# A change to a kernel

A Trainium2 kernel in Tile. Each change is traced through the code before it is run; then its result is given, and at the end why.

## The inputs

From the reference program:

~~~python
kernel_name = 'mk_xattn_ffn_d2_seqx_r4_153a5c'
~~~

The reference program's inputs, by name, type and shape:

~~~text
x: float32 [2, 1024, 256]
ctx_768: float32 [2, 77, 192]
L0_xattn_w_q: float32 [256, 256]
L0_xattn_b_q: float32 [256]
L0_xattn_w_k: float32 [192, 256]
L0_xattn_b_k: float32 [256]
L0_xattn_w_v: float32 [192, 256]
L0_xattn_b_v: float32 [256]
L0_xattn_w_o: float32 [256, 256]
L0_xattn_b_o: float32 [256]
L0_ffn_router_w: float32 [8, 256]
L0_ffn_router_b: float32 [8]
L0_ffn_w1: float32 [8, 256, 1024]
L0_ffn_b1: float32 [8, 1024]
L0_ffn_w2: float32 [8, 1024, 256]
L0_ffn_b2: float32 [8, 256]
L0_ffn_gamma: float32 [256]
L0_ffn_beta: float32 [256]
L1_xattn_ln1_g: float32 [256]
L1_xattn_ln1_b: float32 [256]
L1_xattn_ln2_g: float32 [192]
L1_xattn_ln2_b: float32 [192]
L1_xattn_Wq: float32 [256, 256]
L1_xattn_bq: float32 [256]
L1_xattn_Wk: float32 [192, 256]
L1_xattn_bk: float32 [256]
L1_xattn_Wv: float32 [192, 256]
L1_xattn_bv: float32 [256]
L1_xattn_Wo: float32 [256, 256]
L1_xattn_bo: float32 [256]
L1_ffn_tile_sigs: float32 [8, 32]
L1_ffn_W: float32 [8, 256, 256]
L1_ffn_b: float32 [8, 256]
~~~

## The kernel

This version passes the check below.

~~~python
import math
from contextlib import ExitStack
import concourse.bass as bass
import concourse.tile as tile
from concourse import mybir
from concourse._compat import with_exitstack
from concourse.masks import make_identity
F32 = mybir.dt.float32
AF = mybir.ActivationFunctionType
ALU = mybir.AluOpType
AX = mybir.AxisListType
PSUM = bass.MemoryType.PSUM
P = 128
B, S, D = 2, 1024, 256
L, DC = 77, 192
H, HD = 16, 16
F = 1024
NT, NP = 8, 32
CH = 512
NI = CH // P
NC = B * S // CH
KC = D // P
CK = DC // 2
EPS = 1e-5
C_BQ, C_BK, C_B1, C_G1, C_BE1, C_BQ1, C_BK1, C_BV1, C_G2, C_BE2, C_MASK, C_RANK, N_COL = (
    0, 2, 4, 12, 14, 16, 18, 20, 22, 24, 26, 30, 38,
)
R_BO, R_B2, R_GAMMA, R_BETA, R_BO1, R_BV, N_ROW = range(7)
@with_exitstack
def tile_blocks(ctx: ExitStack, tc: tile.TileContext, a: dict, out: bass.AP):
    nc = tc.nc
    const = ctx.enter_context(tc.tile_pool(name="const", bufs=1))
    work = ctx.enter_context(tc.tile_pool(name="work", bufs=2))
    ps1 = ctx.enter_context(tc.tile_pool(name="ps1", bufs=4, space=PSUM))
    ps2 = ctx.enter_context(tc.tile_pool(name="ps2", bufs=2, space=PSUM))
    def bank(name):
        return ps1.tile([P, 512], F32, tag="bank", name=name)
    def load(name, shape, src, eng=nc.sync):
        t = const.tile(shape, F32, tag=name, name=name)
        eng.dma_start(t, src)
        return t
    def rows_of(w):
        return w.rearrange("(k p) n -> p k n", p=P)
    cx = load("cx", [L, B, DC], a["ctx"].rearrange("b l d -> l b d"))
    x_in = a["x"].rearrange("b s d -> (b s) d").rearrange("(c i p) d -> c p i d", p=P, i=NI)
    xs = [load("x_0", [P, NI, D], x_in[0], nc.scalar)]
    cols = load("cols", [P, N_COL], a["cols"])
    wk = load("wk", [CK, 2, D], a["wk"].rearrange("(k p) n -> p k n", p=CK))
    wv = load("wv", [CK, 2, D], a["wv"].rearrange("(k p) n -> p k n", p=CK))
    rows = load("rows", [P, N_ROW, D], a["rows"].partition_broadcast(P), nc.gpsimd)
    wq = load("wq", [P, KC, D], rows_of(a["wq"]), nc.scalar)
    wo = load("wo", [P, KC, D], rows_of(a["wo"]))
    xs.append(load("x_1", [P, NI, D], x_in[1]))
    w1 = load("w1", [P, KC, F], rows_of(a["w1"][0]))
    w2 = load("w2", [P, F // P, D], rows_of(a["w2"][0]))
    xs += [load(f"x_{c}", [P, NI, D], x_in[c]) for c in range(2, NC)]
    wk1 = load("wk1", [CK, 2, D], a["wk1"].rearrange("(k p) n -> p k n", p=CK))
    wv1 = load("wv1", [CK, 2, D], a["wv1"].rearrange("(k p) n -> p k n", p=CK))
    wqT = load("wqT", [P, KC, D], rows_of(a["wqT"]))
    wo1 = load("wo1", [P, KC, D], rows_of(a["wo1"]))
    sigT = load("sigT", [NP, NT], a["sigT"])
    peT = load("peT", [NP, S], a["peT"])
    bT = load("bT", [NT, D], a["b"])
    wT = load("wT", [P, KC, NT, D], a["wT"].rearrange("(k p) t n -> p k t n", p=P))
    def col(i, p=P):
        return cols[:p, i : i + 1]
    ident = const.tile([P, P], F32, tag="ident", name="ident")
    make_identity(nc, ident)
    mhalf = const.tile([P, NI], F32, tag="mhalf", name="mhalf")
    nc.gpsimd.memset(mhalf, -0.5)
    ones = const.tile([1, P], F32, tag="ones", name="ones")
    nc.gpsimd.memset(ones, 1.0)
    def normed(x, n, d, name, p=P, twice=False):
        st = work.tile([P, NI, nc.vector.BN_STATS_DIM], F32, tag="st", name=f"st_{name}")
        mv = work.tile([P, NI, nc.vector.BN_AGGR_DIM], F32, tag="mv", name=f"mv_{name}")
        rs = work.tile([P, NI], F32, tag="rs", name=f"rs_{name}")
        for i in range(n):
            nc.vector.bn_stats(st[:p, i, :], x[:p, i, :])
            nc.vector.bn_aggr(mv[:p, i, :], st[:p, i, :])
        nc.vector.tensor_scalar(
            rs[:p, :n], mv[:p, :n, 1],
            1.0 + EPS if twice else 1.0, EPS * EPS if twice else EPS, ALU.mult, ALU.add,
        )
        nc.gpsimd.tensor_tensor(rs[:p, :n], rs[:p, :n], mhalf[:p, :n], ALU.pow)
        y = work.tile([P, NI, D], F32, tag="xn", name=f"n_{name}", bufs=3)
        for i in range(n):
            nc.vector.tensor_scalar(
                y[:p, i, :d], x[:p, i, :], mv[:p, i, 0:1], rs[:p, i : i + 1],
                ALU.subtract, ALU.mult,
            )
        return y
    def transposed(x, name):
        y = work.tile([P, KC, CH], F32, tag="xT", name=f"xT_{name}")
        for k in range(KC):
            ps = bank(f"ps_xT_{name}_{k}")
            for i in range(NI):
                nc.tensor.transpose(
                    ps[:, i * P : (i + 1) * P], x[:, i, k * P : (k + 1) * P], ident
                )
            nc.scalar.copy(y[:, k, :], ps)
        return y
    def context_T(x, name, g=None, b=None):
        y = const.tile([CK, 2, B * L], F32, tag=name, name=name)
        ps = bank(f"ps_{name}").rearrange("p (k n) -> p k n", k=2)
        for k in range(2):
            for e in range(B):
                nc.tensor.transpose(
                    ps[:CK, k, e * L : (e + 1) * L],
                    x[:L, e, k * CK : (k + 1) * CK],
                    ident[:L, :L],
                )
        for k in range(2):
            if g is None:
                nc.vector.tensor_copy(y[:, k, :], ps[:CK, k, : B * L])
            else:
                nc.vector.tensor_scalar(
                    y[:, k, :], ps[:CK, k, : B * L], col(g + k, CK), col(b + k, CK),
                    ALU.mult, ALU.add,
                )
        return y
    def projected_T(w, xT, name):
        ps = bank(f"ps_{name}").rearrange("p (g n) -> p g n", g=2)
        for g in range(KC):
            for k in range(2):
                nc.tensor.matmul(
                    ps[:, g, : B * L], w[:, k, g * P : (g + 1) * P], xT[:, k, :],
                    start=k == 0, stop=k == 1,
                )
        return ps
    cxT = context_T(cx, "cxT")
    ps = projected_T(wk, cxT, "k")
    kbd = const.tile([P, B, KC, 4, L], F32, tag="kbd", name="kbd")
    for g in range(KC):
        for h in range(4):
            nc.vector.tensor_scalar(
                kbd[:, :, g, h, :],
                ps[:, g, : B * L].rearrange("p (b l) -> p b l", b=B),
                col(C_BK + g), col(C_MASK + h), ALU.add, ALU.mult,
            )
    vz = const.tile([L, B, H // 2, 2, 2, HD], F32, tag="vz", name="vz")
    nc.gpsimd.memset(vz, 0.0)
    for e in range(B):
        ps = bank(f"ps_v_{e}")
        for k in range(2):
            nc.tensor.matmul(
                ps[:L, :D], cxT[:, k, e * L : (e + 1) * L], wv[:, k, :],
                start=k == 0, stop=k == 1,
            )
        for h in range(2):
            nc.vector.tensor_tensor(
                vz[:, e, :, h, h, :],
                ps[:L, :D].rearrange("p (m h d) -> p m h d", h=2, d=HD)[:, :, h, :],
                rows[:L, R_BV, :].rearrange("p (m h d) -> p m h d", h=2, d=HD)[:, :, h, :],
                ALU.add,
            )
    def second_context():
        n2 = normed(cx, B, DC, "cx", p=L)
        x2T = context_T(n2, "x2T", C_G2, C_BE2)
        kT = const.tile([P, KC, B * L], F32, tag="kT", name="kT")
        vT = const.tile([P, KC, B * L], F32, tag="vT", name="vT")
        for y, w, bias in ((kT, wk1, C_BK1), (vT, wv1, C_BV1)):
            ps = projected_T(w, x2T, f"c{bias}")
            for g in range(KC):
                nc.vector.tensor_scalar(
                    y[:, g, :], ps[:, g, : B * L], col(bias + g), None, ALU.add
                )
        wqk = const.tile([P, KC, B * L], F32, tag="wqk", name="wqk")
        wqkg = const.tile([P, KC, B * L], F32, tag="wqkg", name="wqkg")
        ps = bank("ps_wqk").rearrange("p (g n) -> p g n", g=2)
        for g in range(KC):
            for k in range(KC):
                nc.tensor.matmul(
                    ps[:, g, : B * L], wqT[:, k, g * P : (g + 1) * P], kT[:, k, :],
                    start=k == 0, stop=k == KC - 1,
                )
        for g in range(KC):
            nc.vector.tensor_copy(wqk[:, g, :], ps[:, g, : B * L])
            nc.vector.tensor_scalar(
                wqkg[:, g, :], ps[:, g, : B * L], col(C_G1 + g), None, ALU.mult
            )
        ps = bank("ps_row")
        for k in range(KC):
            nc.tensor.matmul(ps[:1, : B * L], col(C_BQ1 + k), kT[:, k, :], start=k == 0, stop=False)
        for k in range(KC):
            nc.tensor.matmul(
                ps[:1, : B * L], col(C_BE1 + k), wqk[:, k, :], start=False, stop=k == KC - 1
            )
        row = const.tile([1, B * L], F32, tag="row", name="row")
        nc.vector.tensor_copy(row, ps[:1, : B * L])
        vo = const.tile([L, B, D], F32, tag="vo", name="vo")
        ps = bank("ps_vo").rearrange("p (b n) -> p b n", b=B)
        for e in range(B):
            for k in range(KC):
                nc.tensor.matmul(
                    ps[:L, e, :], vT[:, k, e * L : (e + 1) * L], wo1[:, k, :],
                    start=k == 0, stop=k == KC - 1,
                )
        nc.vector.tensor_copy(vo, ps[:L])
        return wqkg, row, vo
    def choices():
        neg = const.tile([NP, NT], F32, tag="neg", name="neg")
        sign = const.tile([NP, NT], F32, tag="sign", name="sign")
        nc.vector.tensor_scalar(neg, sigT, 0.0, None, ALU.is_lt)
        nc.vector.scalar_tensor_tensor(sign, sigT, 0.0, neg, ALU.is_gt, ALU.subtract)
        ns = S // P
        ps = bank("ps_choice")[:, : ns * NT].rearrange("p (s t) -> p s t", t=NT)
        for s in range(ns):
            nc.tensor.matmul(ps[:, s, :], peT[:, s * P : (s + 1) * P], sign, start=True, stop=True)
        top = const.tile([P, ns], F32, tag="top", name="top")
        first = const.tile([P, ns], F32, tag="first", name="first")
        hit = const.tile([P, ns, NT], F32, tag="hit", name="hit")
        oh = const.tile([P, ns, NT], F32, tag="oh", name="oh")
        nc.vector.tensor_reduce(top, ps, AX.X, ALU.max)
        nc.vector.tensor_tensor(
            hit, ps, top.unsqueeze(2).to_broadcast([P, ns, NT]), ALU.is_equal
        )
        rank = cols[:, C_RANK : C_RANK + NT].unsqueeze(1).to_broadcast([P, ns, NT])
        nc.vector.tensor_tensor(hit, hit, rank, ALU.mult)
        nc.vector.tensor_reduce(first, hit, AX.X, ALU.max)
        nc.vector.tensor_tensor(
            oh, hit, first.unsqueeze(2).to_broadcast([P, ns, NT]), ALU.is_equal
        )
        ohT = const.tile([NT, S], F32, tag="ohT", name="ohT")
        for half in range(2):
            ps = bank(f"ps_ohT_{half}")
            for i in range(4):
                nc.tensor.transpose(ps[:NT, i * P : (i + 1) * P], oh[:, half * 4 + i, :], ident)
            nc.vector.tensor_copy(ohT[:, half * 512 : (half + 1) * 512], ps[:NT, :])
        bias = const.tile([P, ns, D], F32, tag="bias", name="bias")
        for m in range(ns // 2):
            ps = bank(f"ps_bias_{m}").rearrange("p (s n) -> p s n", s=2)
            for i in range(2):
                s = 2 * m + i
                nc.tensor.matmul(
                    ps[:, i, :], ohT[:, s * P : (s + 1) * P], bT, start=True, stop=True
                )
            nc.scalar.copy(bias[:, 2 * m : 2 * m + 2, :], ps)
        return oh, bias
    def with_row(y, x, r, op=ALU.add):
        nc.gpsimd.tensor_tensor(y, x, rows[:, r, :].unsqueeze(1).to_broadcast([P, NI, D]), op)
    def attention0(c, x):
        e = c * CH // S
        xT = transposed(normed(x, NI, D, f"a{c}"), f"a{c}")
        with_row(x, x, R_BO)
        qT = work.tile([P, KC, CH], F32, tag="qT", name=f"qT_{c}")
        for g in range(KC):
            ps = bank(f"ps_q_{c}_{g}")
            for k in range(KC):
                nc.tensor.matmul(
                    ps, wq[:, k, g * P : (g + 1) * P], xT[:, k, :],
                    start=k == 0, stop=k == KC - 1,
                )
            nc.scalar.activation(qT[:, g, :], ps, AF.Identity, bias=col(C_BQ + g))
        for i in range(NI):
            tok = slice(i * P, (i + 1) * P)
            pT = work.tile([L, H, P], F32, tag="pT", name=f"pT_{c}_{i}")
            for g in range(KC):
                n = f"{c}_{i}_{g}"
                sc = ps2.tile([P, 2, 512], F32, tag="sc", name=f"sc_{n}")
                for j in range(2):
                    half = slice(j * 64, j * 64 + 64)
                    nc.tensor.matmul(
                        sc[:, j, : 4 * L],
                        qT[half, g, tok],
                        kbd[half, e, g].rearrange("p h l -> p (h l)"),
                        start=True, stop=True,
                    )
                scv = sc[:, :, : 4 * L].rearrange("p j (h l) -> p j h l", l=L)
                mx = work.tile([P, 2, 4], F32, tag="mx", name=f"mx_{n}")
                nc.vector.tensor_reduce(mx, scv, AX.X, ALU.max)
                pr = work.tile([P, 2, 4, L], F32, tag="pr", name=f"pr_{n}", bufs=3)
                nc.vector.tensor_tensor(
                    pr, scv, mx.unsqueeze(3).to_broadcast([P, 2, 4, L]), ALU.subtract
                )
                nc.scalar.activation(pr, pr, AF.Exp, scale=1.0 / math.sqrt(HD))
                sm = work.tile([P, 2, 4], F32, tag="sm", name=f"sm_{n}")
                nc.vector.tensor_reduce(sm, pr, AX.X, ALU.add)
                nc.vector.reciprocal(sm, sm)
                nc.gpsimd.tensor_tensor(
                    pr, pr, sm.unsqueeze(3).to_broadcast([P, 2, 4, L]), ALU.mult
                )
                for j in range(2):
                    ps = bank(f"ps_pT_{n}_{j}")
                    for h in range(4):
                        nc.tensor.transpose(ps[:L, h * P : (h + 1) * P], pr[:, j, h, :], ident)
                    h0 = g * 8 + j * 4
                    nc.scalar.copy(
                        pT[:, h0 : h0 + 4, :], ps[:L].rearrange("p (h t) -> p h t", h=4)
                    )
            ps = bank(f"ps_o_{c}_{i}")
            for g in range(KC):
                for m in range(4):
                    for h in range(2):
                        nc.tensor.matmul(
                            ps[32 * m : 32 * m + 32, g * P : (g + 1) * P],
                            vz[:, e, g * 4 + m, h].rearrange("p a d -> p (a d)"),
                            pT[:, g * 8 + m * 2 + h, :],
                            start=h == 0, stop=h == 1,
                        )
            oT = work.tile([P, KC, P], F32, tag="oT", name=f"oT_{c}_{i}")
            nc.scalar.copy(oT, ps[:, : KC * P].rearrange("p (g t) -> p g t", g=KC))
            ps = bank(f"ps_y_{c}_{i}")
            for g in range(KC):
                nc.tensor.matmul(
                    ps[:, :D], oT[:, g, :], wo[:, g, :], start=g == 0, stop=g == KC - 1
                )
            nc.vector.tensor_tensor(x[:, i, :], ps[:, :D], x[:, i, :], ALU.add)
    def ffn0(c, x):
        t = normed(x, NI, D, f"f{c}")
        tT = transposed(t, f"f{c}")
        tb = work.tile([P, NI, D], F32, tag="tb", name=f"tb_{c}")
        with_row(tb, t, R_B2)
        with_row(x, x, R_BETA)
        hT = []
        for f in range(F // P):
            ps = bank(f"ps_h_{c}_{f}")
            for k in range(KC):
                nc.tensor.matmul(
                    ps, w1[:, k, f * P : (f + 1) * P], tT[:, k, :],
                    start=k == 0, stop=k == KC - 1,
                )
            hT.append(work.tile([P, CH], F32, tag="hT", name=f"hT_{c}_{f}", bufs=12))
            nc.scalar.activation(hT[f], ps, AF.Relu, bias=col(C_B1 + f))
        for i in range(NI):
            ps = bank(f"ps_eo_{c}_{i}")
            for f in range(F // P):
                nc.tensor.matmul(
                    ps[:, :D], hT[f][:, i * P : (i + 1) * P], w2[:, f, :],
                    start=f == 0, stop=f == F // P - 1,
                )
            nc.vector.tensor_tensor(tb[:, i, :], ps[:, :D], tb[:, i, :], ALU.add)
        z = normed(tb, NI, D, f"g{c}")
        with_row(z, z, R_GAMMA, ALU.mult)
        nc.gpsimd.tensor_tensor(x, x, z, ALU.add)
    def attention1(c, x, wqkg, row, vo):
        e = c * CH // S
        keys = slice(e * L, (e + 1) * L)
        xT = transposed(normed(x, NI, D, f"b{c}", twice=True), f"b{c}")
        with_row(x, x, R_BO1)
        ps = bank(f"ps_s1_{c}")
        for i in range(NI):
            to = ps[:, i * L : (i + 1) * L]
            for k in range(KC):
                nc.tensor.matmul(
                    to, xT[:, k, i * P : (i + 1) * P], wqkg[:, k, keys], start=k == 0, stop=False
                )
            nc.tensor.matmul(to, ones, row[:, keys], start=False, stop=True)
        scv = ps[:, : NI * L].rearrange("p (i l) -> p i l", l=L)
        mx = work.tile([P, NI], F32, tag="mx1", name=f"mx1_{c}")
        nc.vector.tensor_reduce(mx, scv, AX.X, ALU.max)
        pr = work.tile([P, NI, L], F32, tag="pr1", name=f"pr1_{c}")
        nc.vector.tensor_tensor(pr, scv, mx.unsqueeze(2).to_broadcast([P, NI, L]), ALU.subtract)
        nc.scalar.activation(pr, pr, AF.Exp, scale=1.0 / math.sqrt(D))
        sm = work.tile([P, NI], F32, tag="sm1", name=f"sm1_{c}")
        nc.vector.tensor_reduce(sm, pr, AX.X, ALU.add)
        nc.vector.reciprocal(sm, sm)
        ps = bank(f"ps_pT1_{c}")
        for i in range(NI):
            nc.tensor.transpose(ps[:L, i * P : (i + 1) * P], pr[:, i, :], ident)
        pT = work.tile([L, CH], F32, tag="pT1", name=f"pT1_{c}")
        nc.scalar.copy(pT, ps[:L])
        for i in range(NI):
            ps = bank(f"ps_y1_{c}_{i}")
            nc.tensor.matmul(
                ps[:, :D], pT[:, i * P : (i + 1) * P], vo[:, e, :], start=True, stop=True
            )
            nc.vector.scalar_tensor_tensor(
                x[:, i, :], ps[:, :D], sm[:, i : i + 1], x[:, i, :], ALU.mult, ALU.add
            )
    def ffn1(c, x, oh, bias):
        s0 = c * NI % (S // P)
        xT = transposed(normed(x, NI, D, f"h{c}"), f"h{c}")
        nc.gpsimd.tensor_tensor(x, x, bias[:, s0 : s0 + NI, :], ALU.add)
        for i in range(NI):
            for m in range(NT // 2):
                ps = bank(f"ps_t_{c}_{i}_{m}")
                for k in range(KC):
                    nc.tensor.matmul(
                        ps,
                        xT[:, k, i * P : (i + 1) * P],
                        wT[:, k, 2 * m : 2 * m + 2, :].rearrange("p t n -> p (t n)"),
                        start=k == 0, stop=k == KC - 1,
                    )
                for u in range(2):
                    nc.vector.scalar_tensor_tensor(
                        x[:, i, :], ps[:, u * D : (u + 1) * D],
                        oh[:, s0 + i, 2 * m + u : 2 * m + u + 1], x[:, i, :],
                        ALU.mult, ALU.add,
                    )
            r0 = c * CH + i * P
            nc.sync.dma_start(out[r0 : r0 + P, :], x[:, i, :])
    second = chosen = None
    for step in range(NC + 3):
        a0, f0, a1, f1 = (c if 0 <= (c := step - n) < NC else None for n in range(4))
        if a0 is not None:
            attention0(a0, xs[a0])
        if f0 is not None:
            ffn0(f0, xs[f0])
        if step == 1:
            second = second_context()
            chosen = choices()
        if a1 is not None:
            attention1(a1, xs[a1], *second)
        if f1 is not None:
            ffn1(f1, xs[f1], *chosen)
def _positions():
    import numpy as np
    pos = np.arange(S, dtype=np.float32)[:, None]
    div = np.exp(np.arange(0, NP, 2, dtype=np.float32) * np.float32(-math.log(10000.0) / NP))
    ang = (pos * div).astype(np.float32)
    pe = np.zeros((S, NP), np.float32)
    pe[:, 0::2] = np.sin(ang)
    pe[:, 1::2] = np.cos(ang)
    rank = np.tile(np.arange(NT, 0, -1, dtype=np.float32), (P, 1))
    mask = (np.arange(P)[:, None] % 64 // HD == np.arange(4)).astype(np.float32)
    return np.ascontiguousarray(pe.T), mask, rank
def _layout(i):
    import numpy as np
    def per_partition(v, p=P):
        v = np.asarray(v).reshape(-1, p).T
        return np.pad(v, ((0, P - p), (0, 0)))
    peT, mask, rank = _positions()
    cols = np.concatenate(
        [per_partition(i[n]) for n in ("L0_xattn_b_q", "L0_xattn_b_k")]
        + [per_partition(np.asarray(i["L0_ffn_b1"])[0])]
        + [
            per_partition(i["L1_xattn_" + n])
            for n in ("ln1_g", "ln1_b", "bq", "bk", "bv")
        ]
        + [per_partition(i["L1_xattn_" + n], CK) for n in ("ln2_g", "ln2_b")]
        + [mask, rank],
        axis=1,
    )
    rows = np.stack(
        [
            np.asarray(i["L0_xattn_b_o"]),
            np.asarray(i["L0_ffn_b2"])[0],
            np.asarray(i["L0_ffn_gamma"]),
            np.asarray(i["L0_ffn_beta"]),
            np.asarray(i["L1_xattn_bo"]),
            np.asarray(i["L0_xattn_b_v"]),
        ]
    )
    return {
        "x": i["x"],
        "ctx": i["ctx_768"],
        "cols": cols,
        "rows": rows,
        "wq": i["L0_xattn_w_q"],
        "wk": i["L0_xattn_w_k"],
        "wv": i["L0_xattn_w_v"],
        "wo": i["L0_xattn_w_o"],
        "w1": i["L0_ffn_w1"],
        "w2": i["L0_ffn_w2"],
        "wqT": np.asarray(i["L1_xattn_Wq"]).T,
        "wk1": i["L1_xattn_Wk"],
        "wv1": i["L1_xattn_Wv"],
        "wo1": i["L1_xattn_Wo"],
        "sigT": np.asarray(i["L1_ffn_tile_sigs"]).T,
        "wT": np.asarray(i["L1_ffn_W"]).transpose(2, 0, 1),
        "b": i["L1_ffn_b"],
        "peT": peT,
    }
def kernel(**inputs):
    import numpy as np
    import concourse.bacc as bacc
    from concourse.bass_utils import run_bass_kernel_spmd
    nc = bacc.Bacc("TRN2", target_bir_lowering=False, num_devices=1)
    arrays, args = {}, {}
    for name, v in _layout(inputs).items():
        v = np.ascontiguousarray(v)
        arrays[f"in_{name}"] = v
        args[name] = nc.dram_tensor(
            f"in_{name}", v.shape, mybir.dt.from_np(v.dtype), kind="ExternalInput"
        ).ap()
    out = nc.dram_tensor("out_0", (B * S, D), F32, kind="ExternalOutput").ap()
    with tile.TileContext(nc) as tc:
        tile_blocks(tc, args, out)
    r = run_bass_kernel_spmd(nc, [arrays], core_ids=[0])
    return r.results[0]["out_0"].reshape(B, S, D)
~~~

## The check

Each version is built for the chip and then run in the instruction-level simulator with its race detector on. The run must end, and the outputs must be finite and agree with the reference within bounds. A version can fail by a data race, a semaphore race, a deadlock, NaN or inf, wrong values, a read of memory that it has not written, or a refusal by the build. The simulator fills memory that was never written with NaN and refuses most reads of bytes that still belong to an earlier tile. Tile gives a tile its slot at its first write; tiles of one tag take their slots in the order in which the code first writes them, while other ready work may be reordered; a deadlock over slots is found when the kernel is built.

## Change 1, to the kernel above

~~~diff
--- before.py
+++ after.py
@@ -4,8 +4,9 @@
 import concourse.tile as tile
 from concourse import mybir
 from concourse._compat import with_exitstack
-from concourse.masks import make_identity
+from concourse.masks import make_identity, make_upper_triangular
 F32 = mybir.dt.float32
+I32 = mybir.dt.int32
 AF = mybir.ActivationFunctionType
 ALU = mybir.AluOpType
 AX = mybir.AxisListType
@@ -16,14 +17,16 @@
 H, HD = 16, 16
 F = 1024
 NT, NP = 8, 32
+NS = S // P
+NB = NS + NT - 1
 CH = 512
 NI = CH // P
 NC = B * S // CH
 KC = D // P
 CK = DC // 2
 EPS = 1e-5
-C_BQ, C_BK, C_B1, C_G1, C_BE1, C_BQ1, C_BK1, C_BV1, C_G2, C_BE2, C_MASK, C_RANK, N_COL = (
-    0, 2, 4, 12, 14, 16, 18, 20, 22, 24, 26, 30, 38,
+C_BQ, C_BK, C_B1, C_G1, C_BE1, C_BQ1, C_BK1, C_BV1, C_G2, C_BE2, C_MASK, C_RANK, C_STEP, C_UPTO, C_BLOCK, C_PART, N_COL = (
+    0, 2, 4, 12, 14, 16, 18, 20, 22, 24, 26, 30, 38, 46, 110, 125, 126,
 )
 R_BO, R_B2, R_GAMMA, R_BETA, R_BO1, R_BV, N_ROW = range(7)
 @with_exitstack
@@ -33,10 +36,15 @@
     work = ctx.enter_context(tc.tile_pool(name="work", bufs=2))
     ps1 = ctx.enter_context(tc.tile_pool(name="ps1", bufs=4, space=PSUM))
     ps2 = ctx.enter_context(tc.tile_pool(name="ps2", bufs=2, space=PSUM))
+    dram = ctx.enter_context(tc.tile_pool(name="dram", bufs=1, space=bass.MemoryType.DRAM))
+    slots = [dram.tile([NB * P, 2 * D], F32, name=f"slots_{e}") for e in range(B)]
     def bank(name):
         return ps1.tile([P, 512], F32, tag="bank", name=name)
-    def load(name, shape, src, eng=nc.sync):
-        t = const.tile(shape, F32, tag=name, name=name)
+    def load(name, shape, src, eng=nc.sync, tag=None, bufs=None):
+        if tag is None:
+            t = const.tile(shape, F32, tag=name, name=name)
+        else:
+            t = work.tile(shape, F32, tag=tag, name=name, bufs=bufs)
         eng.dma_start(t, src)
         return t
     def rows_of(w):
@@ -45,8 +53,12 @@
     x_in = a["x"].rearrange("b s d -> (b s) d").rearrange("(c i p) d -> c p i d", p=P, i=NI)
     xs = [load("x_0", [P, NI, D], x_in[0], nc.scalar)]
     cols = load("cols", [P, N_COL], a["cols"])
-    wk = load("wk", [CK, 2, D], a["wk"].rearrange("(k p) n -> p k n", p=CK))
-    wv = load("wv", [CK, 2, D], a["wv"].rearrange("(k p) n -> p k n", p=CK))
+    wk = load(
+        "wk", [CK, 2, D], a["wk"].rearrange("(k p) n -> p k n", p=CK), tag="blk", bufs=4
+    )
+    wv = load(
+        "wv", [CK, 2, D], a["wv"].rearrange("(k p) n -> p k n", p=CK), tag="blk", bufs=4
+    )
     rows = load("rows", [P, N_ROW, D], a["rows"].partition_broadcast(P), nc.gpsimd)
     wq = load("wq", [P, KC, D], rows_of(a["wq"]), nc.scalar)
     wo = load("wo", [P, KC, D], rows_of(a["wo"]))
@@ -54,23 +66,36 @@
     w1 = load("w1", [P, KC, F], rows_of(a["w1"][0]))
     w2 = load("w2", [P, F // P, D], rows_of(a["w2"][0]))
     xs += [load(f"x_{c}", [P, NI, D], x_in[c]) for c in range(2, NC)]
-    wk1 = load("wk1", [CK, 2, D], a["wk1"].rearrange("(k p) n -> p k n", p=CK))
-    wv1 = load("wv1", [CK, 2, D], a["wv1"].rearrange("(k p) n -> p k n", p=CK))
-    wqT = load("wqT", [P, KC, D], rows_of(a["wqT"]))
-    wo1 = load("wo1", [P, KC, D], rows_of(a["wo1"]))
+    wk1 = load(
+        "wk1", [CK, 2, D], a["wk1"].rearrange("(k p) n -> p k n", p=CK), tag="both", bufs=5
+    )
+    wv1 = load(
+        "wv1", [CK, 2, D], a["wv1"].rearrange("(k p) n -> p k n", p=CK), tag="both", bufs=5
+    )
+    wqT = load("wqT", [P, KC, D], rows_of(a["wqT"]), tag="both", bufs=5)
+    wo1 = load("wo1", [P, KC, D], rows_of(a["wo1"]), tag="both", bufs=5)
     sigT = load("sigT", [NP, NT], a["sigT"])
-    peT = load("peT", [NP, S], a["peT"])
-    bT = load("bT", [NT, D], a["b"])
-    wT = load("wT", [P, KC, NT, D], a["wT"].rearrange("(k p) t n -> p k t n", p=P))
+    peT = load("peT", [NP, S], a["peT"], tag="xn", bufs=3)
     def col(i, p=P):
         return cols[:p, i : i + 1]
     ident = const.tile([P, P], F32, tag="ident", name="ident")
     make_identity(nc, ident)
     mhalf = const.tile([P, NI], F32, tag="mhalf", name="mhalf")
     nc.gpsimd.memset(mhalf, -0.5)
-    ones = const.tile([1, P], F32, tag="ones", name="ones")
+    ones = const.tile([P, P], F32, tag="ones", name="ones")
     nc.gpsimd.memset(ones, 1.0)
-    def normed(x, n, d, name, p=P, twice=False):
+    below = const.tile([P, P], F32, tag="below", name="below")
+    make_upper_triangular(nc, below, val=1.0, diag=False)
+    groups = {}
+    def scatter(to, index, rows_in, group, last):
+        i = nc.gpsimd.indirect_dma_start(
+            out=to, out_offset=bass.IndirectOffsetOnAxis(ap=index, axis=0),
+            in_=rows_in, in_offset=None, bounds_check=last, oob_is_err=False,
+        )
+        for other in groups.setdefault(group, []):
+            tc.declare_no_dep(i.ins, other, reason="no row is written twice")
+        groups[group].append(i.ins)
+    def normed(x, n, d, name, p=P, twice=False, out=None):
         st = work.tile([P, NI, nc.vector.BN_STATS_DIM], F32, tag="st", name=f"st_{name}")
         mv = work.tile([P, NI, nc.vector.BN_AGGR_DIM], F32, tag="mv", name=f"mv_{name}")
         rs = work.tile([P, NI], F32, tag="rs", name=f"rs_{name}")
@@ -82,10 +107,13 @@
             1.0 + EPS if twice else 1.0, EPS * EPS if twice else EPS, ALU.mult, ALU.add,
         )
         nc.gpsimd.tensor_tensor(rs[:p, :n], rs[:p, :n], mhalf[:p, :n], ALU.pow)
-        y = work.tile([P, NI, D], F32, tag="xn", name=f"n_{name}", bufs=3)
+        y = None
+        if out is None:
+            y = work.tile([P, NI, D], F32, tag="xn", name=f"n_{name}", bufs=3)
+            out = [y[:p, i, :d] for i in range(n)]
         for i in range(n):
             nc.vector.tensor_scalar(
-                y[:p, i, :d], x[:p, i, :], mv[:p, i, 0:1], rs[:p, i : i + 1],
+                out[i], x[:p, i, :], mv[:p, i, 0:1], rs[:p, i : i + 1],
                 ALU.subtract, ALU.mult,
             )
         return y
@@ -156,15 +184,15 @@
     def second_context():
         n2 = normed(cx, B, DC, "cx", p=L)
         x2T = context_T(n2, "x2T", C_G2, C_BE2)
-        kT = const.tile([P, KC, B * L], F32, tag="kT", name="kT")
-        vT = const.tile([P, KC, B * L], F32, tag="vT", name="vT")
+        kT = work.tile([P, KC, B * L], F32, tag="hT", name="kT", bufs=10)
+        vT = work.tile([P, KC, B * L], F32, tag="hT", name="vT", bufs=10)
         for y, w, bias in ((kT, wk1, C_BK1), (vT, wv1, C_BV1)):
             ps = projected_T(w, x2T, f"c{bias}")
             for g in range(KC):
                 nc.vector.tensor_scalar(
                     y[:, g, :], ps[:, g, : B * L], col(bias + g), None, ALU.add
                 )
-        wqk = const.tile([P, KC, B * L], F32, tag="wqk", name="wqk")
+        wqk = work.tile([P, KC, B * L], F32, tag="hT", name="wqk", bufs=10)
         wqkg = const.tile([P, KC, B * L], F32, tag="wqkg", name="wqkg")
         ps = bank("ps_wqk").rearrange("p (g n) -> p g n", g=2)
         for g in range(KC):
@@ -202,40 +230,102 @@
         sign = const.tile([NP, NT], F32, tag="sign", name="sign")
         nc.vector.tensor_scalar(neg, sigT, 0.0, None, ALU.is_lt)
         nc.vector.scalar_tensor_tensor(sign, sigT, 0.0, neg, ALU.is_gt, ALU.subtract)
-        ns = S // P
-        ps = bank("ps_choice")[:, : ns * NT].rearrange("p (s t) -> p s t", t=NT)
-        for s in range(ns):
+        ps = bank("ps_choice")[:, : NS * NT].rearrange("p (s t) -> p s t", t=NT)
+        for s in range(NS):
             nc.tensor.matmul(ps[:, s, :], peT[:, s * P : (s + 1) * P], sign, start=True, stop=True)
-        top = const.tile([P, ns], F32, tag="top", name="top")
-        first = const.tile([P, ns], F32, tag="first", name="first")
-        hit = const.tile([P, ns, NT], F32, tag="hit", name="hit")
-        oh = const.tile([P, ns, NT], F32, tag="oh", name="oh")
+        top = const.tile([P, NS], F32, tag="top", name="top")
+        first = const.tile([P, NS], F32, tag="first", name="first")
+        hit = const.tile([P, NS, NT], F32, tag="hit", name="hit")
+        oh = const.tile([P, NS, NT], F32, tag="oh", name="oh")
         nc.vector.tensor_reduce(top, ps, AX.X, ALU.max)
         nc.vector.tensor_tensor(
-            hit, ps, top.unsqueeze(2).to_broadcast([P, ns, NT]), ALU.is_equal
-        )
-        rank = cols[:, C_RANK : C_RANK + NT].unsqueeze(1).to_broadcast([P, ns, NT])
+            hit, ps, top.unsqueeze(2).to_broadcast([P, NS, NT]), ALU.is_equal
+        )
+        rank = cols[:, C_RANK : C_RANK + NT].unsqueeze(1).to_broadcast([P, NS, NT])
         nc.vector.tensor_tensor(hit, hit, rank, ALU.mult)
         nc.vector.tensor_reduce(first, hit, AX.X, ALU.max)
         nc.vector.tensor_tensor(
-            oh, hit, first.unsqueeze(2).to_broadcast([P, ns, NT]), ALU.is_equal
-        )
-        ohT = const.tile([NT, S], F32, tag="ohT", name="ohT")
-        for half in range(2):
-            ps = bank(f"ps_ohT_{half}")
-            for i in range(4):
-                nc.tensor.transpose(ps[:NT, i * P : (i + 1) * P], oh[:, half * 4 + i, :], ident)
-            nc.vector.tensor_copy(ohT[:, half * 512 : (half + 1) * 512], ps[:NT, :])
-        bias = const.tile([P, ns, D], F32, tag="bias", name="bias")
-        for m in range(ns // 2):
-            ps = bank(f"ps_bias_{m}").rearrange("p (s n) -> p s n", s=2)
-            for i in range(2):
-                s = 2 * m + i
-                nc.tensor.matmul(
-                    ps[:, i, :], ohT[:, s * P : (s + 1) * P], bT, start=True, stop=True
-                )
-            nc.scalar.copy(bias[:, 2 * m : 2 * m + 2, :], ps)
-        return oh, bias
+            oh, hit, first.unsqueeze(2).to_broadcast([P, NS, NT]), ALU.is_equal
+        )
+        tid = const.tile([P, NS], I32, tag="tid", name="tid")
+        nc.vector.tensor_scalar(tid, first, -1.0, float(NT), ALU.mult, ALU.add)
+        bias = const.tile([P, NS, D], F32, tag="bias", name="bias")
+        for s in range(NS):
+            nc.gpsimd.indirect_dma_start(
+                out=bias[:, s, :], out_offset=None, in_=a["b"],
+                in_offset=bass.IndirectOffsetOnAxis(ap=tid[:, s : s + 1], axis=0),
+            )
+        ps = bank("ps_before")[:, : (NS + 1) * NT].rearrange("p (s t) -> p s t", t=NT)
+        for s in range(NS):
+            for r in range(s + 1):
+                nc.tensor.matmul(
+                    ps[:, s, :], ones if r < s else below, oh[:, r, :], start=r == 0, stop=r == s
+                )
+        for r in range(NS):
+            nc.tensor.matmul(ps[:, NS, :], ones, oh[:, r, :], start=r == 0, stop=r == NS - 1)
+        steps = cols[:, C_STEP : C_STEP + NS].unsqueeze(1).to_broadcast([P, NT, NS])
+        full = const.tile([P, NT, NS], F32, tag="full", name="full")
+        blocks = const.tile([P, NT], F32, tag="blocks", name="blocks")
+        nc.vector.tensor_tensor(
+            full, ps[:, NS, :].unsqueeze(2).to_broadcast([P, NT, NS]), steps, ALU.is_gt
+        )
+        nc.vector.tensor_reduce(blocks, full, AX.X, ALU.add)
+        upto = const.tile([P, NT, NT], F32, tag="upto", name="upto")
+        end = const.tile([P, NT], F32, tag="end", name="end")
+        nc.vector.tensor_tensor(
+            upto, blocks.unsqueeze(1).to_broadcast([P, NT, NT]),
+            cols[:, C_UPTO : C_UPTO + NT * NT].rearrange("p (t u) -> p t u", t=NT), ALU.mult,
+        )
+        nc.vector.tensor_reduce(end, upto, AX.X, ALU.add)
+        begin = const.tile([P, NT], F32, tag="begin", name="begin")
+        nc.vector.tensor_tensor(begin, end, blocks, ALU.subtract)
+        nc.vector.tensor_scalar(begin, begin, float(P), None, ALU.mult)
+        at = const.tile([P, NS, NT], F32, tag="at", name="at")
+        slot = const.tile([P, NS], F32, tag="slot", name="slot")
+        to = const.tile([P, NS], I32, tag="to", name="to")
+        nc.vector.tensor_tensor(
+            at, ps[:, :NS, :], begin.unsqueeze(1).to_broadcast([P, NS, NT]), ALU.add
+        )
+        nc.vector.tensor_tensor(at, at, oh, ALU.mult)
+        nc.vector.tensor_reduce(slot, at, AX.X, ALU.add)
+        nc.vector.tensor_copy(to, slot)
+        ids = const.tile([P, NS], I32, tag="ids", name="ids")
+        nc.gpsimd.iota(ids, pattern=[[P, NS]], base=0, channel_multiplier=1)
+        zero = work.tile([P, 2 * D], F32, tag="blk", name="zero", bufs=4)
+        nc.gpsimd.memset(zero, 0.0)
+        for e in range(B):
+            nc.sync.dma_start(
+                slots[e].rearrange("(j p) d -> p j d", p=P),
+                zero.unsqueeze(1).to_broadcast([P, NB, 2 * D]),
+            )
+        fill = const.tile([P, NB], I32, tag="fill", name="fill")
+        nc.gpsimd.memset(fill, B * S * 4)
+        pos_d = dram.tile([NB * P, 1], I32, name="pos_d")
+        nc.sync.dma_start(pos_d.rearrange("(p j) one -> p (j one)", j=NB), fill)
+        for s in range(NS):
+            scatter(pos_d, to[:, s : s + 1], ids[:, s : s + 1], "pos", NB * P - 1)
+        pos = const.tile([P, B, NB], I32, tag="pos", name="pos")
+        with nc.allow_non_contiguous_dma(reason="one position each"):
+            nc.sync.dma_start(pos[:, 0, :], pos_d.rearrange("(j p) one -> p (j one)", p=P))
+        for e in range(1, B):
+            nc.vector.tensor_scalar(pos[:, e, :], pos[:, 0, :], float(e * S), None, ALU.add)
+        past = const.tile([P, NB, NT], F32, tag="past", name="past")
+        which = const.tile([P, NB], F32, tag="which", name="which")
+        row = const.tile([P, NB], I32, tag="row_w", name="row_w")
+        nc.vector.tensor_tensor(
+            past, cols[:, C_BLOCK : C_BLOCK + NB].unsqueeze(2).to_broadcast([P, NB, NT]),
+            end.unsqueeze(1).to_broadcast([P, NB, NT]), ALU.is_ge,
+        )
+        nc.vector.tensor_reduce(which, past, AX.X, ALU.add)
+        nc.vector.tensor_scalar(which, which, float(NT - 1), float(P), ALU.min, ALU.mult)
+        nc.vector.tensor_scalar(row, which, col(C_PART), None, ALU.add)
+        wb = const.tile([P, NB, KC * D], F32, tag="wb", name="wb")
+        for j in range(NB):
+            nc.gpsimd.indirect_dma_start(
+                out=wb[:, j, :], out_offset=None, in_=a["wrow"],
+                in_offset=bass.IndirectOffsetOnAxis(ap=row[:, j : j + 1], axis=0),
+            )
+        return to, pos, bias, wb
     def with_row(y, x, r, op=ALU.add):
         nc.gpsimd.tensor_tensor(y, x, rows[:, r, :].unsqueeze(1).to_broadcast([P, NI, D]), op)
     def attention0(c, x):
@@ -253,9 +343,11 @@
             nc.scalar.activation(qT[:, g, :], ps, AF.Identity, bias=col(C_BQ + g))
         for i in range(NI):
             tok = slice(i * P, (i + 1) * P)
-            pT = work.tile([L, H, P], F32, tag="pT", name=f"pT_{c}_{i}")
+            pTs = []
             for g in range(KC):
                 n = f"{c}_{i}_{g}"
+                pT = work.tile([L, H // 2, P], F32, tag="pT", name=f"pT_{n}", bufs=3)
+                pTs.append(pT)
                 sc = ps2.tile([P, 2, 512], F32, tag="sc", name=f"sc_{n}")
                 for j in range(2):
                     half = slice(j * 64, j * 64 + 64)
@@ -283,9 +375,8 @@
                     ps = bank(f"ps_pT_{n}_{j}")
                     for h in range(4):
                         nc.tensor.transpose(ps[:L, h * P : (h + 1) * P], pr[:, j, h, :], ident)
-                    h0 = g * 8 + j * 4
                     nc.scalar.copy(
-                        pT[:, h0 : h0 + 4, :], ps[:L].rearrange("p (h t) -> p h t", h=4)
+                        pT[:, j * 4 : j * 4 + 4, :], ps[:L].rearrange("p (h t) -> p h t", h=4)
                     )
             ps = bank(f"ps_o_{c}_{i}")
             for g in range(KC):
@@ -294,7 +385,7 @@
                         nc.tensor.matmul(
                             ps[32 * m : 32 * m + 32, g * P : (g + 1) * P],
                             vz[:, e, g * 4 + m, h].rearrange("p a d -> p (a d)"),
-                            pT[:, g * 8 + m * 2 + h, :],
+                            pTs[g][:, m * 2 + h, :],
                             start=h == 0, stop=h == 1,
                         )
             oT = work.tile([P, KC, P], F32, tag="oT", name=f"oT_{c}_{i}")
@@ -308,7 +399,7 @@
     def ffn0(c, x):
         t = normed(x, NI, D, f"f{c}")
         tT = transposed(t, f"f{c}")
-        tb = work.tile([P, NI, D], F32, tag="tb", name=f"tb_{c}")
+        tb = work.tile([P, NI, D], F32, tag="tb", name=f"tb_{c}", bufs=1)
         with_row(tb, t, R_B2)
         with_row(x, x, R_BETA)
         hT = []
@@ -319,7 +410,7 @@
                     ps, w1[:, k, f * P : (f + 1) * P], tT[:, k, :],
                     start=k == 0, stop=k == KC - 1,
                 )
-            hT.append(work.tile([P, CH], F32, tag="hT", name=f"hT_{c}_{f}", bufs=12))
+            hT.append(work.tile([P, CH], F32, tag="hT", name=f"hT_{c}_{f}", bufs=10))
             nc.scalar.activation(hT[f], ps, AF.Relu, bias=col(C_B1 + f))
         for i in range(NI):
             ps = bank(f"ps_eo_{c}_{i}")
@@ -344,7 +435,7 @@
                 nc.tensor.matmul(
                     to, xT[:, k, i * P : (i + 1) * P], wqkg[:, k, keys], start=k == 0, stop=False
                 )
-            nc.tensor.matmul(to, ones, row[:, keys], start=False, stop=True)
+            nc.tensor.matmul(to, ones[:1, :], row[:, keys], start=False, stop=True)
         scv = ps[:, : NI * L].rearrange("p (i l) -> p i l", l=L)
         mx = work.tile([P, NI], F32, tag="mx1", name=f"mx1_{c}")
         nc.vector.tensor_reduce(mx, scv, AX.X, ALU.max)
@@ -367,29 +458,38 @@
             nc.vector.scalar_tensor_tensor(
                 x[:, i, :], ps[:, :D], sm[:, i : i + 1], x[:, i, :], ALU.mult, ALU.add
             )
-    def ffn1(c, x, oh, bias):
-        s0 = c * NI % (S // P)
-        xT = transposed(normed(x, NI, D, f"h{c}"), f"h{c}")
-        nc.gpsimd.tensor_tensor(x, x, bias[:, s0 : s0 + NI, :], ALU.add)
-        for i in range(NI):
-            for m in range(NT // 2):
-                ps = bank(f"ps_t_{c}_{i}_{m}")
-                for k in range(KC):
-                    nc.tensor.matmul(
-                        ps,
-                        xT[:, k, i * P : (i + 1) * P],
-                        wT[:, k, 2 * m : 2 * m + 2, :].rearrange("p t n -> p (t n)"),
-                        start=k == 0, stop=k == KC - 1,
-                    )
-                for u in range(2):
-                    nc.vector.scalar_tensor_tensor(
-                        x[:, i, :], ps[:, u * D : (u + 1) * D],
-                        oh[:, s0 + i, 2 * m + u : 2 * m + u + 1], x[:, i, :],
-                        ALU.mult, ALU.add,
-                    )
-            r0 = c * CH + i * P
-            nc.sync.dma_start(out[r0 : r0 + P, :], x[:, i, :])
+    def to_slots(c, x, to, bias):
+        e, s0 = divmod(c * NI, NS)
+        both = [
+            work.tile([P, 2, D], F32, tag="both", name=f"both_{c}_{i}", bufs=5) for i in range(NI)
+        ]
+        normed(x, NI, D, f"h{c}", out=[y[:, 0, :] for y in both])
+        for i, y in enumerate(both):
+            nc.gpsimd.tensor_tensor(y[:, 1, :], x[:, i, :], bias[:, s0 + i, :], ALU.add)
+            scatter(
+                slots[e], to[:, s0 + i : s0 + i + 1], y.rearrange("p a d -> p (a d)"),
+                f"slots{e}", NB * P - 1,
+            )
+    def block(e, j, pos, wb):
+        n = f"{e}_{j}"
+        y = work.tile([P, 2, D], F32, tag="blk", name=f"blk_{n}", bufs=4)
+        nc.sync.dma_start(y.rearrange("p a d -> p (a d)"), slots[e][j * P : (j + 1) * P, :])
+        ps = bank(f"ps_yT_{n}")
+        for k in range(KC):
+            nc.tensor.transpose(ps[:, k * P : (k + 1) * P], y[:, 0, k * P : (k + 1) * P], ident)
+        yT = work.tile([P, KC * P], F32, tag="yT", name=f"yT_{n}")
+        nc.scalar.copy(yT, ps[:, : KC * P])
+        ps = bank(f"ps_t_{n}")
+        for k in range(KC):
+            nc.tensor.matmul(
+                ps[:, :D], yT[:, k * P : (k + 1) * P], wb[:, j, k * D : (k + 1) * D],
+                start=k == 0, stop=k == KC - 1,
+            )
+        r = work.tile([P, D], F32, tag="res", name=f"res_{n}", bufs=3)
+        nc.vector.tensor_tensor(r, ps[:, :D], y[:, 1, :], ALU.add)
+        scatter(out, pos[:, e, j : j + 1], r, "out", B * S - 1)
     second = chosen = None
+    ready = []
     for step in range(NC + 3):
         a0, f0, a1, f1 = (c if 0 <= (c := step - n) < NC else None for n in range(4))
         if a0 is not None:
@@ -402,7 +502,14 @@
         if a1 is not None:
             attention1(a1, xs[a1], *second)
         if f1 is not None:
-            ffn1(f1, xs[f1], *chosen)
+            to, pos, bias, wb = chosen
+            to_slots(f1, xs[f1], to, bias)
+            if (f1 + 1) * NI % NS == 0:
+                ready += [(f1 * NI // NS, j) for j in range(NB)]
+            now = len(ready) if step == NC + 2 else 8
+            for e, j in ready[:now]:
+                block(e, j, pos, wb)
+            del ready[:now]
 def _positions():
     import numpy as np
     pos = np.arange(S, dtype=np.float32)[:, None]
@@ -411,15 +518,19 @@
     pe = np.zeros((S, NP), np.float32)
     pe[:, 0::2] = np.sin(ang)
     pe[:, 1::2] = np.cos(ang)
-    rank = np.tile(np.arange(NT, 0, -1, dtype=np.float32), (P, 1))
     mask = (np.arange(P)[:, None] % 64 // HD == np.arange(4)).astype(np.float32)
-    return np.ascontiguousarray(pe.T), mask, rank
+    t = np.arange(NT)
+    same = np.concatenate(
+        [NT - t, P * np.arange(NS), (t[None, :] <= t[:, None]).reshape(-1), np.arange(NB)]
+    ).astype(np.float32)
+    part = np.arange(P, dtype=np.float32)[:, None]
+    return np.ascontiguousarray(pe.T), np.concatenate([mask, np.tile(same, (P, 1)), part], axis=1)
 def _layout(i):
     import numpy as np
     def per_partition(v, p=P):
         v = np.asarray(v).reshape(-1, p).T
         return np.pad(v, ((0, P - p), (0, 0)))
-    peT, mask, rank = _positions()
+    peT, shapes = _positions()
     cols = np.concatenate(
         [per_partition(i[n]) for n in ("L0_xattn_b_q", "L0_xattn_b_k")]
         + [per_partition(np.asarray(i["L0_ffn_b1"])[0])]
@@ -428,7 +539,7 @@
             for n in ("ln1_g", "ln1_b", "bq", "bk", "bv")
         ]
         + [per_partition(i["L1_xattn_" + n], CK) for n in ("ln2_g", "ln2_b")]
-        + [mask, rank],
+        + [shapes],
         axis=1,
     )
     rows = np.stack(
@@ -457,7 +568,11 @@
         "wv1": i["L1_xattn_Wv"],
         "wo1": i["L1_xattn_Wo"],
         "sigT": np.asarray(i["L1_ffn_tile_sigs"]).T,
-        "wT": np.asarray(i["L1_ffn_W"]).transpose(2, 0, 1),
+        "wrow": np.asarray(i["L1_ffn_W"])
+        .transpose(0, 2, 1)
+        .reshape(NT, KC, P, D)
+        .transpose(0, 2, 1, 3)
+        .reshape(NT * P, KC * D),
         "b": i["L1_ffn_b"],
         "peT": peT,
     }
~~~

### Trace

1. Hunks in order.
- Imports and constants: `make_upper_triangular`, `I32`, NS=8, NB=15, four new column offsets, N_COL=126.
- DRAM pool with `slots_0` and `slots_1`. `load` takes a tag: wk, wv go to "blk" (4), wk1, wv1, wqT, wo1 to "both" (5), peT to "xn" (3). bT and wT go.
- `ones` grows to [P,P], `below` is new, and `scatter` is an indirect DMA with `declare_no_dep`. `normed` gains `out`.
- kT, vT, wqk move to "hT", now bufs=10. `choices` is rewritten to return to, pos, bias, wb.
- pT is split per g with bufs=3, tb gets bufs=1, and attention1 uses `ones[:1, :]`.
- `ffn1` becomes `to_slots` and `block`. The driver keeps `ready`. The host builds `shapes` and `wrow`.

2. Do the column offsets agree with the host? Mask has 4 columns from 26 and rank 8 from 30. Steps have 8 from 38, upto 64 from 46, block 15 from 110, part 1 at 125. The total is 126, as N_COL says, and `cols` loads exactly that.

3. Does SBUF hold it? Bytes per partition, small tiles rounded to 32.
- Const: cx 1536, four x 16384, cols 512, rows 6144, wq and wo 4096, w1 and w2 16384, sigT 32: 45088. ident, mhalf, ones, below 1568: 46656. cxT 1248, kbd 4928, vz 4096, x2T 1248, wqkg 1248, row 640, vo 2048: 62112. Choice tiles through tid 672, bias 8192: 70976. full to ids 960, fill to row_w 800, wb 15*512*4=30720: 103456.
- Work: st, mv, rs 320; xn 12288; xT 8192; qT 8192; pT 12288; mx 64; pr 7392; sm 64; oT 2048; tb 4096; hT 20480; mx1, pr1, sm1 2624; pT1 4096; blk 8192; both 10240; yT 2048; res 3072: 105696.
- The sum is 209152. The Trainium skill's SBUF page gives about 208 KiB usable, or 212992. It fits by about 3,700 bytes. PSUM stays at 4 + 2*2 = 8 banks.

4. Can "xn" lock up? peT holds one of three slots from the first loads until `ps_choice` in step 1. The first writes are a0, a1, f0, g0, cx. With slots drawn from a free pool two remain: a0 frees after its transposes, a1 likewise, f0 after `with_row(tb, t, R_B2)` and its transposes. g0 frees after the add into x, and n2 after `context_T`. None of these waits for the choice, so peT's release is reached.

5. Can "both" or "blk" lock up? The four weights fill four of five "both" slots, and all are last read in `second_context` at step 1. `to_slots` first asks at step 3, for four tiles; chunk 1 needs chunk 0's scatters only. In "blk", wk and wv are read at the start, `zero` frees after two DMAs, and each block frees after its add.

6. Can "hT" lock up with 10? ffn0(0) takes eight, kT and vT take the last two, and wqk waits for a release by the ps_eo matmuls. Those banks precede the second context's banks in code order and need only hT, so they run. At step 2, f1's tiles wait for kT, vT and wqk, all consumed in `second_context`. With tb at one slot, the next `with_row` waits for the preceding g normalisation, which comes earlier. pT has three: both halves of i plus g=0 of i+1; g=1 of i+1 waits for ps_o of i, whose bank is first written earlier.

7. Are the slot numbers right? `below[k,p]` is 1 for k<p, so lhsT `below` counts earlier tokens in the same group. For s=0, r runs 0 only, start and stop both true. For s=3, r=0..2 uses ones and r=3 below. For s=7 there are eight matmuls. Groups close one after another on disjoint columns of one bank, so each `start` clears bits only of closed groups. Column NS holds the totals.

8. `full` is count > 128s, so blocks = ceil(count/128). The sum is at most 15, since 1024 tokens over 8 types give at most 8+7. `end` sums u<=t, begin=(end-blocks)*128. A token's slot is begin plus its rank: unique, and below 1920. The values are small integers and exact in fp32; copies into I32 tiles lose nothing.

9. Does block j get the right weights? `past` counts types with end<=j, capped at 7, and row=which*128+p lies in 0..1023. `wrow` is W[t,out,in] moved to [t,in,out], split into KC, P and regrouped to row t*128+p, column k*256+n. `wb[:, j, k * D : (k + 1) * D]` is that chunk and `yT` chunk k is its partner. The result adds y[:,1]=x+bias, bias gathered by tid=8-first. This matches the former one-hot sum, whose other terms were multiplied by zero.

10. Padding: what does an unused slot hold? `zero` fills all 1920 rows of each slots tensor, so blocks read finite numbers. `fill` is 8192; for e=1, 9216. Both exceed B*S-1=2047, and `oob_is_err=False` drops the row. ids are 128s+p, all 1024 written, so each output row is written once.

11. Who writes the DRAM before each read? Fill by sync, scatters on Pool, `pos` read by sync, all on the tile pos_d. The DMA page says issue order on a queue does not order data, so the reader must wait for every one of eight scatters. `declare_no_dep` names only scatter-to-scatter pairs, so the edge from each scatter to the reader remains, provided the tracker keeps all eight writers in its history. That lies in unseen lines. The removed pairs are truly disjoint by step 8. Fill before scatter is a cross-queue dependency on the first scatter at least. The same holds for zero, `slots{e}` and the block loads.

12. Do `slots_0` and `slots_1` share a tag with bufs=1? They pass names and no tag. The printed lines do not show how the default is formed when a name is passed; distinct names point to distinct storage. It remains a small doubt.

13. Driver trips: step 3 (f1=0) readies none; step 4 (f1=1) readies 15 and runs 8; step 5 runs 7; step 6 equals NC+2, readies 15 for e=1 and runs all. Every chunk's scatters precede its blocks.

14. Operand legality: gpsimd ops touch only SBUF (x, bias, both, fill, ids). VectorE ops take one PSUM input. `ones[:1, :]` pairs with `row` on one partition. `normed` with `out` given writes D columns over P partitions; n2 still takes the default path.

15. Weighing: no certain fault appears. The riskiest access is the block read of `slots[e]` after eight unordered scatters; it is closed by `scatter` passing only earlier members of its own group to `declare_no_dep`, leaving the load's edges. Residual risk is a DRAM race if the tracker drops writers, then the default tag, then the margin of about 3,700 bytes. The forecast is a pass.

Verdict before the run: it passes the check (chance of passing: 75 in 100).

### Result

The version passed the check.

## Why change 1 passed

A near version produced NaN or inf:

~~~text
NonfiniteError: slots_0_69 has 22528 nan elements, 34.375%
~~~

From that version to this one:

~~~diff
--- before.py
+++ after.py
@@ -292,4 +292,11 @@
         ids = const.tile([P, NS], I32, tag="ids", name="ids")
         nc.gpsimd.iota(ids, pattern=[[P, NS]], base=0, channel_multiplier=1)
+        zero = work.tile([P, 2 * D], F32, tag="blk", name="zero", bufs=4)
+        nc.gpsimd.memset(zero, 0.0)
+        for e in range(B):
+            nc.sync.dma_start(
+                slots[e].rearrange("(j p) d -> p j d", p=P),
+                zero.unsqueeze(1).to_broadcast([P, NB, 2 * D]),
+            )
         fill = const.tile([P, NB], I32, tag="fill", name="fill")
         nc.gpsimd.memset(fill, B * S * 4)
~~~

The version passes because every row that `block` loads has been written. `choices` rounds each type's tokens up to whole blocks of 128, so a slots tensor has 1920 rows for 1024 tokens. `scatter` in `to_slots` writes only the 1024, while `block` loads all 128 rows of a block through `slots[e][j * P : (j + 1) * P, :]`. The other 896 rows get their bytes from the `zero` tile and the loop that copies it into each `slots[e]`.

The near version lacks exactly those lines. Its message counts 22528 NaN elements at 34.375%, so the checked piece has 65536 elements, which is 128 x 512, one block. 22528 / 512 is 44: 44 unwritten rows beside 84 scattered ones. The access is likely the block load of `slots[0]`; the message names the tensor, not the instruction.

The deciding rule comes from the checker's text and the message: memory never written holds NaN. The results of padding rows are dropped later, since `fill` is 8192 and the bound on the scatter to `out` is 2047, but that does not excuse the earlier read. What the padding rows would hold or do on a chip is not shown (not run).

The trace in hindsight. The forecast was right. Step 10 decided it: "`zero` fills all 1920 rows of each slots tensor" is exactly what the near version lacks. Step 15 ranks the ordering after the scatters as the riskiest access, though the near run broke at the padding rows. The totals recount: 103456 + 105696 = 209152, leaving about 3,700; the last column is 125; at most 8 + 7 = 15 blocks. Step 11 rests on unseen tracker lines and step 12 on a guess about the default tag. The pass, with the race detector on, shows only that neither led to a failure in this run, and the build settles the space. None of this settles the chip.

To carry over. When a change scatters rows into a padded DRAM buffer and loads whole blocks back, check that some line first writes the padding rows, even if their results are later dropped by a bounds check.
